# A change to a kernel

A Trainium2 kernel in Tile. Each change is traced through the code before it is run; then its result is given, and at the end why.

## The inputs

From the reference program:

~~~python
kernel_name = 'mk_conv_seq_d2_conv_nchw1024_94f0dd'
~~~

The reference program's inputs, by name, type and shape:

~~~text
x: float32 [4, 1024, 32, 32]
L0_conv_w_qkv: float32 [3072, 1024]
L0_conv_b_qkv: float32 [3072]
L0_conv_q_norm_w: float32 [1024]
L0_conv_k_norm_w: float32 [1024]
L0_conv_w_proj: float32 [1024, 1024]
L0_conv_norm_out_w: float32 [1024]
L1_conv_w1: float32 [256, 1024, 1, 1]
L1_conv_b1: float32 [256]
L1_conv_g1: float32 [256]
L1_conv_be1: float32 [256]
L1_conv_w2: float32 [256, 256, 3, 3]
L1_conv_b2: float32 [256]
L1_conv_g2: float32 [256]
L1_conv_be2: float32 [256]
L1_conv_w3: float32 [1024, 256, 1, 1]
L1_conv_b3: float32 [1024]
L1_conv_g3: float32 [1024]
L1_conv_be3: float32 [1024]
L1_conv_residual_scale: float32 [1]
~~~

## The kernel

This version passes the check below. Parts that the changes do not touch are left out, as marked.

~~~python
from collections import deque
from contextlib import ExitStack
import numpy as np
import concourse.bass as bass
import concourse.tile as tile
from concourse import mybir
from concourse.masks import make_identity
from concourse._compat import with_exitstack
F32 = mybir.dt.float32
AF = mybir.ActivationFunctionType
ALU = mybir.AluOpType
AX = mybir.AxisListType
PSUM = bass.MemoryType.PSUM
DRAM = bass.MemoryType.DRAM
P = 128
B, C, H, W = 4, 1024, 32, 32
N = H * W
NT = C // P
HD = 64
NHP = C // (2 * HD)
CH = 512
NCH = N // CH
FB = P
NFB = C // FB
PL = 256
NPT = PL // P
EPS_RMS = 1e-6
EPS_BN = 1e-5
WQ, WK, WV, WP, W1 = 0, NFB, 2 * NFB, 3 * NFB, 4 * NFB
_COLS = [
# ... lines 31 to 34 left out
COL = {}
# ... lines 36 to 39 left out
NVEC = _at
SWAP = [i ^ 1 for i in range(32)]
NH = NT // 2
NG = NT // 2
QH = P // 4
SUMS = ("S2", "S1", "S3", "S4")
OUTER = ("A11", "A12", "S2", "S3", "S1", "S4", "A22")
TARGET = ("22", "11", "12", "21", "22", "12", "21")
QT = CH // 2
DEN_MIN, DEN_MAX = 1e-9, 1e15
@with_exitstack
def layers_kernel(ctx, tc, x, wblk, w2, w3, vecs, cos, sin, out):
    nc = tc.nc
    flag = ctx.enter_context(tc.tile_pool(name="flag", bufs=1))
    bad = flag.tile([1, 1], mybir.dt.int32, name="bad")
    program(tc, x, wblk, w2, w3, vecs, cos, sin, out, bad)
    shifted = nc.values_load(bad[0:1, 0:1], min_val=0, max_val=P)
    with tc.If(shifted > 0):
        program(tc, x, wblk, w2, w3, vecs, cos, sin, out, None)
@with_exitstack
def program(ctx, tc, x, wblk, w2, w3, vecs, cos, sin, out, bad):
# ... lines 61 to 63 left out
    const = ctx.enter_context(tc.tile_pool(name=f"const{u}", bufs=1))
    dram = ctx.enter_context(tc.tile_pool(name=f"dram{u}", bufs=1, space=DRAM))
    x1d = dram.tile([NT, P, B * N], F32, name=f"x1d{u}")
    h1d = dram.tile([NPT, P, B * N], F32, name=f"h1d{u}")
    ones = const.tile([P, P], F32, name="ones")
    nc.vector.memset(ones, 1.0)
    halves = const.tile([P, QH], F32, name="halves")
# ... lines 71 to 73 left out
    eps_rms = const.tile([P, 1], F32, name="eps_rms")
    nc.vector.memset(eps_rms, EPS_RMS)
    eps_q = const.tile([P, 1], F32, name="eps_q")
    nc.vector.memset(eps_q, HD * EPS_RMS)
    eps_bn = const.tile([P, 1], F32, name="eps_bn")
    nc.vector.memset(eps_bn, EPS_BN)
    vec = const.tile([P, NVEC], F32, name="vec")
    nc.gpsimd.dma_start(vec, vecs)
    def col(name, i=0):
        return vec[:, COL[name] + i : COL[name] + i + 1]
    wqk = const.tile([P, NT], F32, name="wqk")
# ... lines 85 to 87 left out
    wqk_other = const.tile([P, NT], F32, name="wqk_other")
    nc.vector.stream_shuffle(wqk_other, wqk, SWAP)
    alpha = const.tile([P, 1], F32, name="alpha")
    sp = [const.tile([P, 1], F32, name=f"sp{i}") for i in range(5)]
# ... lines 92 to 105 left out
    h2stats = const.tile([P, NPT, B * NCH, nc.vector.BN_STATS_DIM], F32, name="h2stats")
    h1stats = const.tile([P, NPT, B * NCH, nc.vector.BN_STATS_DIM], F32, name="h1stats")
    wd = dram.tile([4 * NG, len(SUMS), P, NH * P], F32, name=f"wd{u}")
    wd2 = dram.tile([4, len(OUTER), len(SUMS), P, CH], F32, name=f"wd2{u}")
    dens = dram.tile([P, CH], F32, name=f"dens{u}")
    inv_d = dram.tile([3 * B, N], F32, name=f"inv_d{u}")
    norms_done = list(range(3 * B))
    with tc.tile_pool(name=f"st{u}", bufs=2) as st, ExitStack() as s:
        tp = s.enter_context(tc.tile_pool(name=f"tp{u}", bufs=1))
        kp = s.enter_context(tc.tile_pool(name=f"kp{u}", bufs=1))
        wring = s.enter_context(tc.tile_pool(name=f"wring{u}", bufs=8))
        tmp = s.enter_context(tc.tile_pool(name=f"tmp{u}", bufs=4))
        big = s.enter_context(tc.tile_pool(name=f"big{u}", bufs=3))
        acc = s.enter_context(tc.tile_pool(name=f"acc{u}", bufs=2))
        inner = s.enter_context(ExitStack())
        kv = inner.enter_context(tc.tile_pool(name=f"kv{u}", bufs=1))
        xp = inner.enter_context(tc.tile_pool(name=f"xp{u}", bufs=1))
        cosT = tp.tile([P, N], F32, tag="cos", name="cosT")
        sinT = tp.tile([P, N], F32, tag="sin", name="sinT")
        def load_tables(queue):
            for i in range(2):
                queue.dma_start(sinT[i::2, :], sin[1 - i :: 2, :])
            queue.dma_start(cosT, cos)
        ident = None
        if bad is None:
            ident = kv.tile([P, P], F32, name="ident")
# ... lines 132 to 136 left out
        def psum_for(stage):
            open_pools.close()
            psum.clear()
            sizes = {
                "proj": [("o1", [P, CH], 4), ("o2", [P, CH], 4)],
                "att": [("sc", [P, 2, CH], 3), ("cx", [P, 2, CH], 1)],
            }[stage]
            for name, shape, bufs in sizes:
                pool = open_pools.enter_context(
                    tc.tile_pool(name=f"{name}{u}{nc.next_id()}", bufs=bufs, space=PSUM, reuse_waits="tile")
                )
                psum[name] = (pool, shape)
        def bank(kind, name):
            pool, shape = psum[kind]
            return pool.tile(shape, F32, tag=kind, name=name)
        def temp(name):
            return tmp.tile([P, CH], F32, tag="tmp", name=name)
        def big_temp(name):
            return big.tile([P, N], F32, tag="big", name=name)
        def load_x(b, c, rows=range(NT), queue=nc.sync):
            for i in rows:
                queue.dma_start(xs[b][:, i, half[c]], x[b, i * P : (i + 1) * P, half[c]])
        def chunk(name):
            return wring.tile([P, NH, P], F32, tag="w", name=name)
        def flat(t):
            return t.rearrange("p a b -> p (a b)")
        def block(base, f, ih, name):
            t = chunk(f"w_{name}")
            nc.sync.dma_start(flat(t), wblk[base + f][:, ih * NH * P : (ih + 1) * NH * P])
            return t
# ... lines 167 to 179 left out
        TT = 0.21
        later, waiting = [], deque()
        pace = {"at": 0, "room": 0.0, "hold": False, "tables": 0.0}
        def spend(cost):
            pace["room"] -= cost
        def after(n, step):
            later.append((pace["at"] + n, step))
        def product_done(share=1.0):
            pace["at"] += share
            pace["room"] = min(pace["room"] + share, 1.2)
            due = [s for at, s in sorted(later, key=lambda e: e[0]) if at <= pace["at"]]
            later[:] = [(at, s) for at, s in later if at > pace["at"]]
            for step in due:
                step()
            while waiting and pace["room"] > 0 and not pace["hold"]:
                next_waiting()
        def next_waiting():
            cost, step = waiting.popleft()
            spend(cost)
            step()
        def rest(leave=0):
            while later or len(waiting) > leave:
                product_done()
        def sums(ts, bs, i):
            at, low = slice(i, i + 2), slice(i + NH, i + NH + 2)
            b11, b12, b21, b22 = (bs[:, r, h] for r in (at, low) for h in half)
            t1, t2, t4 = (t[:, at, :] for t in ts)
            nc.vector.tensor_tensor(t1, b12, b11, ALU.subtract)
            nc.vector.tensor_tensor(t2, b22, t1, ALU.subtract)
            nc.vector.tensor_tensor(b12, b22, b12, ALU.subtract)
            nc.vector.tensor_tensor(t4, b21, t2, ALU.subtract)
        def queue_sums(ts, bs):
            for i in range(0, NH, 2):
                waiting.append((7 * TT, lambda i=i: sums(ts, bs, i)))
        def project(b, base, bs, ts, outs, bias, squares, tag, w1=None):
            right = {
# ... lines 216 to 220 left out
            def product(o, w, name, first, last):
                r = right[name]
                for i in range(NH):
                    nc.tensor.matmul(
                        o, w[:, i, :], r(i), start=first and i == 0, stop=last and i == NH - 1,
                        skip_group_check=True,
                    )
            def take(out, o, c):
                if c is None:
                    nc.scalar.copy(out, o)
                else:
                    nc.scalar.activation(out, o, AF.Identity, bias=col(bias, c))
            def add(out, o, c):
                spend(TT)
                nc.vector.scalar_tensor_tensor(out, o, col(bias, c), out, ALU.add, ALU.add)
            def add_sbuf(out, t):
                spend(TT)
                nc.vector.tensor_tensor(out, t, out, ALU.add)
# ... lines 239 to 282 left out
        def quarters(of, ob, tb, oq, tq, tokens=False):
            if tokens:
                return of[:, 4 * tb + 2 * tq : 4 * tb + 2 * tq + 2, ob * CH + oq * QT : ob * CH + (oq + 1) * QT]
            return of[:, 4 * ob + 2 * oq : 4 * ob + 2 * oq + 2, tb * CH + tq * QT : tb * CH + (tq + 1) * QT]
        def quarter(t, base, k, oq, iq, queue=nc.sync):
            ob, ih = {"A11": (0, 0), "A12": (0, 1), "A22": (1, 1)}.get(OUTER[k], (None, None))
            if ob is None:
                at = base // NT * NG + 2 * oq
                src = wd[at : at + 2, SUMS.index(OUTER[k]), :, iq * QT : (iq + 1) * QT]
            else:
                at = base + ob * NG + 2 * oq
                src = wblk[at : at + 2][:, :, ih * CH + iq * QT : ih * CH + (iq + 1) * QT]
            queue.dma_start(t.rearrange("p (g f) -> p g f", g=2), src.rearrange("g p f -> p g f"))
        def prepare(which, base, k, alloc, queue):
            a11, a12, a21, a22 = a = alloc(f"pre_{which}_{k}")
            for i, t in enumerate(a):
                quarter(t, base, k, i // 2, i % 2, queue)
            def make():
                nc.vector.tensor_tensor(a22, a21, a22, ALU.add)
                nc.vector.tensor_tensor(a21, a11, a21, ALU.subtract)
                nc.vector.tensor_tensor(a11, a22, a11, ALU.subtract)
                nc.vector.tensor_tensor(a12, a12, a11, ALU.subtract)
                for m, t in enumerate((a11, a22, a21, a12)):
                    nc.gpsimd.dma_start(wd2[which, k, m], t)
            return make
# ... lines 308 to 312 left out
            def make():
                nc.vector.tensor_tensor(a22, a21, a22, ALU.add)
                nc.vector.tensor_tensor(a21, a11, a21, ALU.subtract)
                nc.vector.tensor_tensor(a11, a22, a11, ALU.subtract)
                nc.vector.tensor_tensor(a12, a12, a11, ALU.subtract)
                for o, t in enumerate((a11, a22, a21, a12)):
                    nc.gpsimd.dma_start(wd[base // NT * NG + g, o], t)
            return make
        def stay(tile, g):
            return lambda name: [tile[:, 2 * o + g // 2, half[g % 2]] for o in (0, 3, 2, 1)]
# ... lines 323 to 328 left out
            def make():
                nc.vector.tensor_tensor(a22, a21, a22, ALU.add)
                nc.vector.tensor_tensor(a21, a11, a21, ALU.subtract)
                nc.vector.tensor_tensor(a11, a22, a11, ALU.subtract)
                nc.vector.tensor_tensor(a12, a12, a11, ALU.subtract)
                for m, t in enumerate((a11, a22, a21, a12)):
                    nc.gpsimd.dma_start(wd2[which, k, m].rearrange("p (g f) -> p g f", g=2), t)
            return make
        def pieces(name):
            return [flat(chunk(f"w_{name}_{i}")) for i in range(4)]
        def big_pieces(name):
            return [t[:, h] for t in (big_temp(f"{name}_{i}") for i in range(2)) for h in half]
        def inner_sums(right, room, k, part):
            t1, t2, t3, t4 = room(k)
            spend(2 * TT)
            if part == 0:
                nc.vector.tensor_tensor(t1, right(k, 0, 1), right(k, 0, 0), ALU.subtract)
                nc.vector.tensor_tensor(t2, right(k, 1, 1), t1, ALU.subtract)
            else:
                nc.vector.tensor_tensor(t3, right(k, 1, 1), right(k, 0, 1), ALU.subtract)
                nc.vector.tensor_tensor(t4, right(k, 1, 0), t2, ALU.subtract)
        ahead = []
        def project2(b, which, base, right, room, spare, first, dest, tokens, tag, ready):
            n, H2 = f"{tag}_{b}", 0.5
            w, banks_, t_ = {}, {}, {}
            def weights(k):
                w[k] = [chunk(f"w_{n}_{k}_{m}") for m in range(7)]
                for m, t in enumerate(w[k]):
                    if m in (0, 1, 6):
                        quarter(flat(t), base, k, m // 6, m and 1)
                    else:
                        nc.sync.dma_start(flat(t), wd2[which, k, m - 2])
            def mm(o, wt, r, first, last):
                wt = flat(wt).rearrange("p (g i f) -> p g i f", g=2, i=2)
                for q in range(2):
                    for i in range(2):
                        at = dict(start=first and q == 0 and i == 0, stop=last and q == 1 and i == 1)
                        if tokens:
                            nc.tensor.matmul(
                                o[:, q].rearrange("p (g f) -> p g f", g=2), r[:, i, q * P : (q + 1) * P],
                                wt[:, :, i, :], skip_group_check=True, **at,
                            )
                        else:
                            nc.tensor.matmul(o[:, q], wt[:, q, i, :], r[:, i, :], skip_group_check=True, **at)
            def b_(k, iq, tq):
                return right(k, iq, tq)
            def inner(k, part):
                t_[k] = room(k)
                inner_sums(right, room, k, part)
            def bank2(kind, name):
                return bank(kind, name).rearrange("p (q e) -> p q e", q=2)
            def target(k, oq, tq):
                ob, tb = (int(i) - 1 for i in TARGET[k])
                return quarters(dest, ob, tb, oq, tq, tokens)
            def part(k, oq, tq):
                return spare(k, oq, tq) if k > 4 else target(k, oq, tq)
            def add(out, a, b):
                spend(TT)
                nc.vector.tensor_tensor(out, a, b, ALU.add)
            def part_done(k, oq, tq):
                if k > 4:
                    add(target(k, oq, tq), target(k, oq, tq), part(k, oq, tq))
            def add_to(k, oq, tq, o):
                add(part(k, oq, tq), part(k, oq, tq), o)
                part_done(k, oq, tq)
            def whole(c, h):
                ob, tb = (int(i) - 1 for i in c)
                if tokens:
                    return dest[:, 4 * tb + 2 * h : 4 * tb + 2 * h + 2, ob * CH : (ob + 1) * CH]
                return dest[:, 4 * ob + 2 * h : 4 * ob + 2 * h + 2, half[tb]]
            def block_sum(c, other):
                for h in range(2):
                    spend(2 * TT)
                    nc.vector.tensor_tensor(whole(c, h), whole(c, h), whole(other, h), ALU.add)
            def outer_done(k):
                pairs = {1: ["11 22"], 2: ["12 22"], 3: ["21 12"], 4: ["12 22", "22 21"]}
                for pair in pairs.get(k, []):
                    block_sum(*pair.split())
                finished = {1: "11", 4: "22", 5: "12", 6: "21"}
                if k in finished:
                    ready(finished[k])
            def start(k):
                weights(k)
                o = banks_[k] = [bank2("o1", f"p1_{n}_{k}"), None, None]
                mm(o[0], w[k][0], b_(k, 0, 0), True, False)
                nc.scalar.copy(part(k, 0, 0), o[0])
                product_done(H2)
            def second(k):
                o = banks_[k][1] = bank2("o2", f"p2_{n}_{k}")
                mm(o, w[k][1], b_(k, 1, 0), True, True)
                after(2 * H2, lambda: add_to(k, 0, 0, o))
                product_done(H2)
# ... lines 421 to 426 left out
            for k in range(len(OUTER)):
                more = k + 1 < len(OUTER)
                pace["hold"] = tokens and not more
                o = banks_[k][0]
                mm(o, w[k][2], t_[k][1], False, False)
# ... lines 432 to 466 left out
        def qk_proj(b, base, bs, ts, bias, dst, tag, w1=None, two=None, bias_later=False):
            total = acc.tile([P, N], F32, tag="tot", name=f"sq{tag}_{b}")
            seen = set()
            def outs(g):
                return [dst[:, f, h] for f in (g, g + NG) for h in half]
            def squares(at, c, bias=None):
                bias = 0.0 if bias is None else bias
                if c not in seen:
                    seen.add(c)
                    nc.scalar.activation(total[:, half[c]], at, AF.Square, bias=bias)
                    return
                sq = temp(f"sq_{tag}_{b}")
                nc.scalar.activation(sq, at, AF.Square, bias=bias)
                def more():
                    spend(TT)
                    nc.vector.tensor_tensor(total[:, half[c]], total[:, half[c]], sq, ALU.add)
                after(0.5, more)
# ... lines 484 to 486 left out
            def ready(c):
                ob, tb = (int(i) - 1 for i in c)
                for i in range(NG):
                    f = ob * NG + i
                    def done(f=f):
                        at = dst[:, f, half[tb]]
                        if bias and not bias_later:
                            nc.scalar.activation(at, at, AF.Identity, bias=col(bias, f))
                        squares(at, tb, col(bias, f) if bias and bias_later else None)
                    after(0.5 * (i + 1), done)
            project2(b, two[0], base, *two[1:], dst, False, tag, ready)
            return total
        def operand(bs, ts):
            def right(k, iq, tq):
                name = OUTER[k]
                at = slice(2 * iq, 2 * iq + 2), slice(tq * QT, (tq + 1) * QT)
                if name in ("S2", "S1", "A22"):
                    return ts[{"S1": 0, "S2": 1, "A22": 2}[name]][:, at[0], at[1]]
                rb, tb = {"A11": (0, 0), "A12": (1, 0), "S3": (0, 1), "S4": (1, 1)}[name]
                return quarters(bs, rb, tb, iq, tq)
            return right
        def in_place(bs, ts, dest, tokens):
            right = operand(bs, ts)
            def room(k):
                e = [
                    quarters(dest, 1, 0, i, j, tokens) if k < 2 else right(0, i, j)
                    for i in range(2) for j in range(2)
                ]
                if k < 2:
                    e[3 - k] = quarters(dest, 0, 1, 1, 1 - k, tokens)
                    return e[0], e[1], e[2], e[3]
                return e[0], e[1], right(k, 0, 1), e[2 + k % 2]
            def spare(k, oq, tq):
                return right(1, k % 2, 1) if (oq, tq) == (0, 1) else right(1, oq, 0)
            return right, room, spare
        def beside(bs, ts, units, odd):
            def room(k):
                at = 8 + 4 * ((k + odd) % 2)
                return units[at : at + 4]
            def spare(k, oq, tq):
                return units[2 * (k % 2)] if (oq, tq) == (0, 1) else units[4 + 2 * oq]
            return operand(bs, ts), room, spare
        def inverse_rms(total, eps, scale, name, then):
            r = temp(f"rms_{name}")[:, :QT]
            row = inv_d[norms_done.pop(0)]
            def root():
                o = bank("o2" if name in ("q_0", "k_0") else "o1", f"ss_{name}")[:, :QT]
                for q in range(4):
                    nc.tensor.matmul(
                        o[q * QH : (q + 1) * QH, :], ones[:, :QH], total[:, q * QT : (q + 1) * QT],
                        start=True, stop=True,
                    )
                nc.scalar.activation(r, o, AF.Sqrt, bias=eps, scale=scale)
                after(0.5, invert)
            def invert():
                spend(3 * TT)
                nc.vector.reciprocal(r, r)
                nc.gpsimd.dma_start(row.rearrange("(q t) -> q t", q=4), r[::QH, :])
                nc.gpsimd.dma_start(total, row.partition_broadcast(P))
                after(2.5, then)
            after(4, root)
        def rope(b, dst, total, eps, scale, w, tag, biased=True):
            def tables():
                for t in (sinT, cosT):
                    nc.vector.tensor_tensor(t, t, total, ALU.mult)
            def turn(f):
                k, other = dst[:, f, :], big_temp(f"{tag}s_{b}_{f}")
                for i, (t, table) in enumerate(((other, sinT), (k, cosT))):
                    if w is not None:
                        nc.vector.scalar_tensor_tensor(t, k, w[i][:, f : f + 1], table, ALU.mult, ALU.mult)
                    elif biased:
                        nc.vector.tensor_tensor(t, k, table, ALU.mult)
                    else:
                        nc.vector.scalar_tensor_tensor(t, k, col("bq", f), table, ALU.add, ALU.mult)
                for i in range(2):
                    nc.gpsimd.dma_start(dst[i::2, f, :], other[1 - i :: 2, :], accum_op=ALU.add)
                if f == NT - 1 and (b, tag) != (B - 1, "k"):
                    load_tables(nc.gpsimd)
                    pace["tables"] = pace["at"] + 3.7
            def then():
                if pace["at"] < pace["tables"]:
                    after(pace["tables"] - pace["at"], then)
                    return
                waiting.append((4 * TT, tables))
                for f in range(NT):
                    waiting.append((4 * TT, lambda f=f: turn(f)))
            inverse_rms(total, eps, scale, f"{tag}_{b}", then)
        def shifts(q_all, k_all, n, hp, c):
            rows = []
            for j in range(2):
                d = slice(j * HD, (j + 1) * HD)
                row = temp(f"row_{n}_{j}")[0:1, :]
                for t in range(CH // P):
                    sc = bank("sc", f"sm_{n}_{j}_{t}")
                    q = q_all[d, hp, c * CH + t * P : c * CH + (t + 1) * P]
                    for kh in range(N // CH):
                        nc.tensor.matmul(sc[:, kh], q, k_all[d, hp, half[kh]], start=True, stop=True)
                    m = acc.tile([P, 1], F32, tag="m", name=f"m_{n}_{j}_{t}")
                    nc.vector.tensor_reduce(m, sc.rearrange("p a k -> p (a k)"), AX.X, ALU.max, negate=True)
                    o = bank("sc", f"mt_{n}_{j}_{t}")[:, 0]
                    nc.tensor.matmul(o[0:1, :P], m, ident, start=True, stop=True)
                    nc.vector.tensor_copy(row[:, t * P : (t + 1) * P], o[0:1, :P])
                rows.append(row)
            return rows
        def mean_of_v(q_all, c, hp, w, engine=nc.gpsimd):
            cx = q_all[:, hp, half[c]]
            nc.vector.tensor_tensor(cx, cx, w, ALU.mult)
            engine.tensor_scalar(cx, cx, col("bv", hp), None, ALU.add)
        def attention(b, c, q_all, k_all, v, probs_, late, ready, extra, slow, steps_in_all, load_parts, fold, then, own):
            at = half[c]
            sums_, contexts = [], []
            for hp in range(NHP):
                n = f"{b}_{c}_{hp}"
                rows = shifts(q_all, k_all, n, hp, c) if bad is None else None
                probs = []
                for t in range(N // P):
                    p = probs_[:, t]
                    sc = bank("sc", f"sc_{n}_{t}")
                    for keys in (low, high):
                        for j, d in enumerate((low, high)):
                            nc.tensor.matmul(
                                sc[keys, j], k_all[d, hp, t * P + keys.start : t * P + keys.stop], q_all[d, hp, at],
                                start=True, stop=bad is not None,
                            )
                    if bad is None:
                        for j in range(2):
                            nc.tensor.matmul(sc[:, j], ones[0:1, :], rows[j], start=False, stop=True)
                    nc.scalar.activation(p, sc, AF.Exp)
                    if t == (3 if b == 0 else 1) and late:
                        late.pop(0)()
                    if t in (5, 6) and biases:
                        biases.pop(0)()
                    if b == 0 and t == 2 and half_done and half_done[0][0] <= c * NHP + hp:
                        half_done.pop(0)[1]()
                    if t == 1:
                        if b == 0:
                            d_ = own[hp % 4 // 2][:, hp % 2 * 2 : hp % 2 * 2 + 2, :]
                        elif fold and hp % 2 == 0:
                            d_ = fold[hp // 4][:, hp % 4 // 2 * 2 : hp % 4 // 2 * 2 + 2, :]
                        else:
                            d_ = acc.tile([P, 2, CH], F32, tag="tot", name=f"den_{n}")
                    if t == 3:
                        load_parts()
                    if t == 1:
                        nc.vector.tensor_tensor(d_, probs[0], p, ALU.add)
                    elif t > 1:
                        nc.vector.tensor_tensor(d_, d_, p, ALU.add)
                    probs.append(p)
                if (c, hp) == (NCH - 1, NHP - 1):
                    then()
                o = bank("cx", f"cx_{n}")
                for t in range(N // P):
                    for j in range(2):
                        h0 = (2 * hp + j) * HD
                        for i, keys in enumerate((low, high)):
                            nc.tensor.matmul(
                                o[j * HD : (j + 1) * HD, i], v[keys, t, h0 : h0 + HD], probs[t][keys, j],
                                start=(t == 0), stop=(t == N // P - 1),
                            )
                cx = q_all[:, hp, at]
                nc.scalar.copy(cx, o[:, 0])
                if b == 0 and (c, hp) != (NCH - 1, NHP - 1):
                    other = temp(f"cx_{n}")
                    nc.scalar.copy(other, o[:, 1])
                    nc.gpsimd.dma_start(cx, other, accum_op=ALU.add)
                else:
                    contexts.append((cx, o[:, 1]))
                sums_.append(d_)
                if hp % 2 == min(b, 1) or (c, hp) == (NCH - 1, NHP - 1):
                    for r in ready:
                        if b > 0:
                            mean_of_v(q_all, *r)
                        elif (c, hp) == (NCH - 1, NHP - 1):
                            mean_of_v(q_all, *r, nc.vector)
                        else:
                            mean_and_bias(q_all, *r)
                    ready.clear()
                if fold:
                    halve(hp, d_, fold[hp // 4][:, hp % 4 // 2 * 2 : hp % 4 // 2 * 2 + 2, :])
                    if hp % 4 == 3:
                        eights.append((hp + 2, lambda n=n, hp=hp: sum_of_eight(b, n, hp, fold[hp // 4], ready)))
                if half_done and half_done[0][0] <= c * NHP + hp:
                    half_done.pop(0)[1]()
                if slow:
                    slow.pop(0)()
                if waiting:
                    next_waiting()
                slots = NCH * NHP - 1
                if extra and steps_in_all == 0 and hp > 0:
                    extra.pop(0)()
                for _ in range(len(extra) - -(-steps_in_all * max(slots - 1 - c * NHP - hp, 0) // slots) if steps_in_all else 0):
                    extra.pop(0)()
                if contexts:
                    nc.vector.tensor_tensor(contexts[0][0], *contexts.pop(0), ALU.add)
                if eights and eights[0][0] <= c * NHP + hp:
                    eights.pop(0)[1]()
                if hp % 2 == 0 or fold:
                    continue
                if (c, hp) == (NCH - 1, NHP - 1):
                    def last(ds=sums_):
                        last_inverses(b, c, hp, n, sums_of_four(n, ds), ready)
                    if b == 0:
                        after(0.5, last)
                    else:
                        last()
                else:
                    late.append(lambda n=n, hp=hp, ds=sums_: inverses(b, c, hp, n, sums_of_four(n, ds), ready))
                sums_ = []
        def sums_of_four(n, sums_):
            if n == f"0_{NCH - 1}_{NHP - 1}":
                dn = bank("o2", f"dn_{n}")
            else:
                dn = bank("sc", f"dn_{n}")[:, 0]
            for i, d_ in enumerate(sums_):
                for j in range(2):
                    q = slice((2 * i + j) * QH, (2 * i + j + 1) * QH)
                    nc.tensor.matmul(dn[q, :], ones[:, :QH], d_[:, j], start=True, stop=True)
            return dn
        half_done, eights, biases = [], [], []
        def mean_and_bias(q_all, c, hp, w):
            cx = q_all[:, hp, half[c]]
            nc.vector.tensor_tensor(cx, cx, w, ALU.mult)
            biases.append(lambda: nc.scalar.activation(cx, cx, AF.Identity, bias=col("bv", hp)))
        low, high = slice(0, P // 2), slice(P // 2, P)
        def halve(hp, d_, home):
            if hp % 2 == 0:
                nc.gpsimd.dma_start(home[low], home[high], accum_op=ALU.add)
            else:
                nc.gpsimd.dma_start(home[high], d_[high])
                nc.gpsimd.dma_start(home[high], d_[low], accum_op=ALU.add)
        def sum_of_eight(b, n, hp, home, ready):
            dn = bank("sc", f"dn_{n}")[:, 0]
            for i in range(4):
                nc.tensor.matmul(dn[i * QH : (i + 1) * QH, :], halves, home[:, i, :], start=True, stop=True)
            r = temp(f"rec_{n}")
            nc.scalar.copy(r, dn)
            k = 2 * b * NCH * NHP + 2 * (hp - 3)
            few, rows = to_few(n, k, 8, r[:: QH // 2, :])
            def invert():
                nc.vector.reciprocal(few, few)
                nc.sync.dma_start(rows, few)
                for i in range(2):
                    at = k + 4 * i
                    spread(0, hp - 2 + 2 * i, n + f"_{i}", ready, [dens[at : at + 2, :], dens[at + 2 : at + 4, :]])
            half_done.append((hp + 3, invert))
        def to_few(n, k, rows_, r):
            nc.sync.dma_start(dens[k : k + rows_, :], r)
            per = rows_ * CH // P
            few = st.tile([P, 8 * CH // P], F32, tag="few", name=f"few_{n}")[:, :per]
            rows = dens[k : k + rows_, :].rearrange("r (a t) -> (r a) t", t=per)
            nc.sync.dma_start(few, rows)
            return few, rows
        def inverses(b, c, hp, n, dn, ready):
            r = temp(f"rec_{n}")
            k = 2 * ((b * NCH + c) * NHP + hp - 1)
            nc.scalar.copy(r, dn)
            few, rows = to_few(n, k, 4, r[::QH, :])
            def invert():
                nc.vector.reciprocal(few, few)
                nc.sync.dma_start(rows, few)
                spread(c, hp, n, ready, [dens[k + j : k + j + 3 : 2, :] for j in range(2)])
            half_done.append((c * NHP + hp + 2 if b == 0 and (c, hp) != (NCH - 1, NHP - 3) else 0, invert))
        def last_inverses(b, c, hp, n, dn, ready):
            k = 2 * ((b * NCH + c) * NHP + hp - 1)
            r = temp(f"rec_{n}")
            nc.scalar.copy(r, dn)
            nc.vector.reciprocal(r, r)
            nc.gpsimd.dma_start(dens[k : k + 4, :], r[::QH, :])
            spread(c, hp, n, ready, [dens[k + j : k + j + 3 : 2, :] for j in range(2)], nc.gpsimd)
        def spread(c, hp, n, ready, rows, queue=nc.sync):
            w = big_temp(f"inv_{n}")
            for j in range(2):
                queue.dma_start(
                    w[j * HD : (j + 1) * HD, :].rearrange("p (i t) -> p i t", i=2), rows[j].partition_broadcast(HD)
                )
            for i in range(2):
                ready.append((c, hp - 1 + i, w[:, half[i]]))
        def o_norm(b, total, ys):
            def norm(f):
                y = ys[:, f, :]
                nc.vector.scalar_tensor_tensor(y, y, col("ow", f), total, ALU.mult, ALU.mult)
                nc.gpsimd.dma_start(x1d[f, :, b * N : (b + 1) * N], y)
            def then():
                waiting.extend([(2 * TT, lambda f=f: norm(f)) for f in range(NT)])
            inverse_rms(total, eps_rms, 1.0 / C, f"y_{b}", then)
        def last_norm(b, total, ys):
            def norm(f):
                y = ys[:, f, :]
                nc.vector.scalar_tensor_tensor(y, y, col("ow", f), total, ALU.mult, ALU.mult)
                nc.gpsimd.dma_start(y, x[b, f * P : (f + 1) * P, :], accum_op=ALU.add)
                if f == NT - 1:
                    for i in range(NT):
                        nc.gpsimd.dma_start(x1d[i, :, b * N : (b + 1) * N], ys[:, i, :])
            def then():
                waiting.extend([(2 * TT, lambda f=f: norm(f)) for f in range(NT)])
            inverse_rms(total, eps_rms, 1.0 / C, f"y_{b}", then)
        def conv1_weights(name):
            return [[block(W1, f, ih, f"c1_{name}_{f}_{ih}") for ih in range(2)] for f in range(NPT)]
        def conv1(b, f, c, w, ys, then=None):
            o = bank("o2", f"c1_{b}_{c}_{f}")
            for i in range(NT):
                ih, ii = divmod(i, NH)
                nc.tensor.matmul(
                    o, w[f][ih][:, ii, :], ys[:, i, half[c]], start=(i == 0), stop=(i == NT - 1)
                )
                if i == NH - 1:
                    product_done()
            h = temp(f"h1_{b}_{c}_{f}")
            nc.scalar.activation(h, o, AF.Identity, bias=col("b1", f))
            def done():
                keep_h1(b, f, c, h)
                if then is not None:
                    then()
            after(1, done)
            product_done()
        def keep_h1(b, f, c, h):
            nc.vector.bn_stats(h1stats[:, f, b * NCH + c, :], h)
            nc.sync.dma_start(h1d[f, :, b * N + c * CH : b * N + (c + 1) * CH], h)
        def conv1_sums(w):
            (a11, a12), (a21, a22) = w
            s2, s1, s3, s4 = (chunk(f"c1_{o}") for o in SUMS)
            nc.vector.tensor_tensor(s1, a21, a22, ALU.add)
            nc.vector.tensor_tensor(s2, s1, a11, ALU.subtract)
            nc.vector.tensor_tensor(s3, a11, a21, ALU.subtract)
            nc.vector.tensor_tensor(s4, a12, s2, ALU.subtract)
            return s2, s1, s3, s4
        def t_sums(ys, t1, t2, i, steps=range(4)):
            at, low = slice(i, i + 2), slice(i + NH, i + NH + 2)
            b11, b12, b21, b22 = (ys[:, r, h] for r in (at, low) for h in half)
            for out, p, q in [(t1, b12, b11), (t2, b22, t1), (b12, b22, b12), (b21, b21, t2)][steps[0] : steps[-1] + 1]:
                nc.vector.tensor_tensor(out, p, q, ALU.subtract)
        mine = {}
        def four(o, wt, rows, first, last):
            for i in range(NH):
                nc.tensor.matmul(
                    o, wt[:, i, :], rows(i), start=first and i == 0, stop=last and i == NH - 1,
                    skip_group_check=True,
                )
# ... lines 825 to 832 left out
            def done():
                nc.vector.scalar_tensor_tensor(h, o2, col("b1", 0), h, ALU.add, ALU.add)
                keep_h1(b, 0, 0, h)
# ... lines 836 to 853 left out
            def done22():
                nc.vector.tensor_tensor(h22, h22, p5, ALU.add)
                keep_h1(b, 1, 1, h22)
# ... lines 857 to 860 left out
            def done12():
                nc.vector.scalar_tensor_tensor(h12, o2, col("b1", 0), h12, ALU.add, ALU.add)
                keep_h1(b, 0, 1, h12)
# ... lines 864 to 871 left out
        def norm_of(stats, g, be, name):
            mv = st.tile([P, nc.vector.BN_AGGR_DIM], F32, tag="mv", name=f"mv_{name}")
            nc.vector.bn_aggr(mv, stats.rearrange("p a s -> p (a s)"))
            sc = st.tile([P, 1], F32, tag=f"sc{name[0]}", name=f"sc_{name}")
            nc.scalar.activation(sc, mv[:, 1:2], AF.Sqrt, bias=eps_bn)
            nc.vector.reciprocal(sc, sc)
            nc.vector.tensor_tensor(sc, sc, g, ALU.mult)
            sh = st.tile([P, 1], F32, tag=f"sh{name[0]}", name=f"sh_{name}")
            nc.vector.tensor_tensor(sh, mv[:, 0:1], sc, ALU.mult)
            nc.vector.tensor_tensor(sh, be, sh, ALU.subtract)
            return sc, sh
        uw = {}
        def filters():
# ... lines 885 to 887 left out
            def load():
                for dy in range(3):
                    for dx, slot in enumerate((0, 1, 3)):
                        nc.gpsimd.dma_start(
                            raw[dy][:, slot, :].rearrange("p (c f) -> p c f", c=NPT), taps[:, :, 3 * dy + dx, :]
                        )
            steps.append(load)
            two = [tp.tile([P, 2, CH], F32, tag=n, name=f"u2_{n}") for n in ("cos", "sin")]
            def sums_of(g0, g1, g2, new):
                nc.vector.tensor_tensor(new, g0, g2, ALU.add)
                nc.scalar.mul(g1, g1, 0.5)
                nc.vector.scalar_tensor_tensor(g1, new, 0.5, g1, ALU.mult, ALU.add)
                nc.vector.tensor_tensor(new, new, g1, ALU.subtract)
            for dy in range(3):
                r = raw[dy]
                steps.append(lambda r=r: sums_of(r[:, 0], r[:, 1], r[:, 3], r[:, 2]))
            for h in range(2):
                js = slice(2 * h, 2 * h + 2)
                steps.append(lambda h=h, js=js: sums_of(*(raw[dy][:, js] for dy in range(3)), two[h]))
            for i in range(4):
                for j in range(4):
                    uw[i, j] = two[j // 2][:, j % 2] if i == 2 else raw[(0, 1, None, 2)[i]][:, j]
            return steps
        def read_back(b, rows=range(NT), queue=nc.sync):
            for i in rows:
                queue.dma_start(back[b][:, i, :], x1d[i, :, b * N : (b + 1) * N])
        def x_tile(b):
            return xp.tile([P, NT, N], F32, tag="x", name=f"x_{b}")
        def t_tiles(b):
            return [tp.tile([P, NH, CH], F32, tag=f"T{i}", name=f"t{i}_{b}") for i in range(3)]
        def v_room(name):
            return kv.tile([P, N // P, C], F32, tag="v", name=name)
        def units_of(room):
            units = [flat(room[:, i // 2 : i // 2 + 1, :])[:, half[i % 2]] for i in range(16)]
            return [t.rearrange("p (q e) -> p q e", q=2) for t in units]
        def weight_parts(parts, first, step, lag, alloc):
            for i, part in enumerate(parts):
                after(first + i * step, lambda part=part: after(lag, part(alloc, nc.gpsimd)))
        def pieces_of(tile, cols=NCH):
            at = deque(tile[:, i, h] for i in range(tile.shape[1]) for h in half[:cols])
            def alloc(name):
                at.rotate(-4)
                return [at[i] for i in range(-4, 0)]
            return alloc
# ... lines 932 to 938 left out
        def blocks_of(base):
            return [lambda alloc, queue, g=g: prepare_blocks(base, g, alloc, queue) for g in range(NG)]
# ... lines 941 to 963 left out
        for b in range(B):
            units = units_of(room)
            q_all = kv.tile([P, NT, N], F32, tag="q", name=f"q_{b}")
            two2 = None
            if b > 0:
                two2 = [beside(xs[b], ts[b], units, odd) for odd in (1, 0)]
                two2.append(in_place(xs[b], ts[b], room, True))
                ahead.append(two2[1][:2])
            two = (0, *two2[0], False) if b > 0 else None
            if b == 0:
                unused = kp.tile([P, NT, N], F32, tag="k", name="unused")
# ... lines 975 to 982 left out
            k_all = kp.tile([P, NT, N], F32, tag="k", name=f"k_{b}")
            if b > 0:
                ahead.append(two2[2][:2])
            two = (3, *two2[1], False) if b > 0 else None
            if b == 0:
# ... lines 988 to 1004 left out
            def load_parts():
                while todo and len(made) < 2:
                    made.append(todo.pop(0)(pieces, nc.sync))
            extra = [lambda: made.pop(0)()] * len(todo)
            load_parts()
            late, ready, steps_in_all = [], [], len(extra)
            def add_residual(f, b=b - 1):
                nc.gpsimd.dma_start(
                    x1d[f, :, b * N : (b + 1) * N], x[b, f * P : (f + 1) * P, :], accum_op=ALU.add
                )
            slow = [lambda: None] * 3 + [lambda f=f: add_residual(f) for f in range(NT)] if b > 0 else []
            probs_ = xp.tile([P, N // P, 2, CH], F32, tag="x", name=f"p_{b}")
            fold = [None, None]
            own = None
            if b == 0:
                own = [tp.tile([P, NH, CH], F32, tag=t, name=f"den_{b}_{t}") for t in ("T0", "T2")]
            if b > 0:
                fold[0] = [tp.tile([P, NH, CH], F32, tag=t, name=f"den_{b}_{t}") for t in ("T0", "T2")]
            tc_, two = [], []
            def then(b=b, q_all=q_all, tc_=tc_, two=two):
                yt[b] = kp.tile([P, NT, N], F32, tag="k", name=f"y_{b}")
                two += [2, *in_place(q_all, tc_, yt[b], False), False]
                for part in range(2):
                    inner_sums(two[1], two[2], 0, part)
            for c in range(NCH):
                if (b, c) == (B - 1, NCH - 1):
                    extra = filters()
                attention(
                    b, c, q_all, k_all, v, probs_, late, ready, extra, slow, steps_in_all, load_parts, fold[c], then, own
                )
            psum_for("proj")
# ... lines 1036 to 1039 left out
            def means(q_all=q_all, ready=ready):
                for r in ready:
                    mean_of_v(q_all, *r, nc.vector)
# ... lines 1043 to 1045 left out
            if b + 1 < B:
# ... lines 1047 to 1055 left out
                for i in range(0, NH, 2):
                    def queue(b=b, i=i):
                        waiting.append((7 * TT, lambda: sums(ts[b + 1], xs[b + 1], i)))
                    after(3 + 1.5 * (2 * i + 3) + 2, queue)
            else:
# ... lines 1061 to 1065 left out
                def first_sums(i):
                    t2[i] = big_temp(f"t2_1_{i}").rearrange("p (a t) -> p a t", a=2)
                    t_sums(back[1], t1[:, i : i + 2, :], t2[i], i, range(3))
                for i in range(0, NH, 2):
                    after(15 + 3 * i, lambda i=i: waiting.append((5 * TT, lambda: first_sums(i))))
            if b + 1 < B:
                ahead.append(beside(xs[b + 1], ts[b + 1], units_of(room), 1)[:2])
            ty = qk_proj(b, WP, q_all, tc_, None, yt[b], "y", None, two)
            if b + 1 < B:
# ... lines 1075 to 1078 left out
        back[2] = kv.tile([P, NT, N], F32, tag="q", name="back")
# ... lines 1080 to 1104 left out
        if bad is not None:
            dt = temp("dens")
            nc.sync.dma_start(dt, dens)
            lim = [const.tile([P, 1], F32, name=f"lim{i}") for i in range(2)]
# ... lines 1109 to 1114 left out
        vp = s.enter_context(tc.tile_pool(name=f"vp{u}", bufs=1, reuse_waits="tile"))
        hx = s.enter_context(tc.tile_pool(name=f"hx{u}", bufs=3, reuse_waits="tile"))
        pad = [vp.tile([P, H + 2, W + 2], F32, name=f"pad{i}") for i in range(NPT)]
        cols = vp.tile([P, 4, H + 2, W // 2], F32, name="cols")
        for i in range(NPT):
            nc.gpsimd.memset(pad[i], 0.0)
        TR, TC = H // 2, W // 2
        n1, n2, vt, h1, h2 = {}, {}, {}, {}, {}
        def load_h1(b):
            for i in range(NPT):
                h1[b, i] = hx.tile([P, N], F32, tag="hx", name=f"h1l_{b}_{i}")
                nc.sync.dma_start(h1[b, i], h1d[i, :, b * N : (b + 1) * N])
        def fill(b, i):
            nc.scalar.activation(
                pad[i][:, 1 : H + 1, 1 : W + 1], h1[b, i].rearrange("p (a c) -> p a c", a=H), AF.Relu,
                bias=n1[i][1], scale=n1[i][0],
            )
        def differences(out, d, k):
            d0, d1, d2, d3 = d
            p, q, op = (
                (d0, d2, ALU.subtract), (d1, d2, ALU.add), (d2, d1, ALU.subtract), (d1, d3, ALU.subtract)
            )[k]
            nc.vector.tensor_tensor(out, p, q, op)
        def across(i, j):
            d = pad[i].rearrange("p r (c q) -> p q r c", q=2)
            differences(cols[:, j], (d[:, 0, :, :TC], d[:, 1, :, :TC], d[:, 0, :, 1:], d[:, 1, :, 1:]), j)
        def down(b, i, row, j=None):
            if (b, i) not in vt:
                vt[b, i] = vp.tile([P, 4, 4, TR * TC], F32, tag=f"V{b % 2}{i}", name=f"V_{b}_{i}")
            if j is None or isinstance(j, slice):
                js = slice(0, 4) if j is None else j
                d = cols[:, js].rearrange("p j (r q) c -> p q j r c", q=2)
# ... lines 1147 to 1153 left out
        def transform(b, i):
            return [lambda j=j: across(i, j) for j in range(4)] + [lambda r=r: down(b, i, r) for r in range(4)]
        def norm1(f):
            n1[f] = norm_of(h1stats[:, f], col("g1", f), col("be1", f), f"1_{f}")
        def first_channels():
            norm1(0)
            fill(0, 0)
            for js in (slice(1, 3), slice(0, 4, 3)):
                for j in range(4)[js]:
                    across(0, j)
                for row in range(4):
                    down(0, 0, row, js)
            fill(1, 0)
        def other_channels():
            norm1(1)
            fill(0, 1)
            for j in (1, 2, 0, 3):
                across(1, j)
                for r in range(2):
                    down(0, 1, r, j)
            for r in range(2, 4):
                down(0, 1, r)
# ... lines 1176 to 1183 left out
        ps = s.enter_context(tc.tile_pool(name=f"ps2{u}", bufs=8, space=PSUM, reuse_waits="tile"))
        banks, nq = {}, {}
        def uv(b, f, h, which, i):
            for o, j in zip(banks[b, f, h], (1, 2) if which == 0 else (0, 3)):
                for r in range(2):
                    nc.tensor.matmul(
                        o[:, r * TR * TC : (r + 1) * TR * TC],
                        uw[2 * h + r, j][:, i * PL + f * P : i * PL + (f + 1) * P], vt[b, i][:, 2 * h + r, j],
                        start=which == 0 and i == 0 and r == 0, stop=which == 1 and i == NPT - 1 and r == 1,
                        skip_group_check=True,
                    )
        def start_banks(b, f, h):
            banks[b, f, h] = [ps.tile([P, CH], F32, tag="mm", name=f"c2{q}_{b}_{f}_{h}") for q in "xy"]
        def copies(b, f, h):
            out = []
            for q, o in zip("xy", banks[b, f, h]):
                t = temp(f"c2{q}_{b}_{f}_{h}")
                nc.scalar.copy(t, o)
                out.append(t)
            banks[b, f, h] += out
        def outputs(b, f, h):
            ox, oy, m1, m2 = banks[b, f, h]
            n = nq[h] = acc.tile([P, 2, CH], F32, tag="tot", name=f"n_{b}_{f}_{h}")
# ... lines 1207 to 1228 left out
        h2_all = kp.tile([P, NT, N], F32, tag="k", name="h2")
# ... lines 1230 to 1232 left out
        def x1_home(f):
            if f % 4 not in homes:
                if f % 4 < 2:
                    t = vp.tile([P, B, N], F32, tag=f"V0{f % 4}", name=f"x1_{f}")
                    homes[f % 4] = [t[:, b] for b in range(B)]
                else:
                    homes[f % 4] = []
                    for tag in (("T0", "T1"), ("T2", "cos", "sin"))[f % 4 - 2]:
                        t = tp.tile([P, 2 if tag[0] == "T" else 1, N], F32, tag=tag, name=f"x1_{f}_{tag}")
                        homes[f % 4] += [t[:, i] for i in range(t.shape[1])]
            return homes[f % 4]
        def load_x1(f):
            for b in range(B):
                x1[f, b] = x1_home(f)[b]
                nc.sync.dma_start(x1[f, b], x1d[f, :, b * N : (b + 1) * N])
        due = None
        for b in range(B):
# ... lines 1250 to 1283 left out
            if b == 0 and bad is not None:
                o = ps.tile([P, CH], F32, tag="mm", name="fit")
# ... lines 1286 to 1291 left out
        h3s = [vp.tile([P, B, N], F32, tag=f"V1{i}", name=f"h3_{i}") for i in range(2)]
        def residual(f, b, sc, at):
            h = h3s[f % 2][:, b, at]
            nc.vector.scalar_tensor_tensor(h, h, sc, x1[f, b][:, at], ALU.mult, ALU.add)
        def finish(f, b, sh, at):
            h = h3s[f % 2][:, b, at]
            nc.scalar.activation(h, h, AF.Relu, bias=sh)
            nc.sync.dma_start(out[b, f * P : (f + 1) * P, at], h)
        norms = {}
        whole = slice(0, N)
        for f in range(NT):
            if f > 0 and f + 2 < NT:
                load_x1(f + 2)
            stats = st.tile([P, B * NCH, nc.vector.BN_STATS_DIM], F32, tag="s3", name=f"s3_{f}")
            os = [ps.tile([P, CH], F32, tag="mm", name=f"c3_{f}_{i}") for i in range(B * NCH)]
# ... lines 1307 to 1309 left out
            for i, k in order:
# ... lines 1311 to 1319 left out
                nc.vector.bn_stats(stats[:, i, :], h)
                if f > 0 and 1 <= i < 1 + B:
                    residual(f - 1, i - 1, norms[f - 1][0], whole)
                if f > 0 and 2 <= i < 2 + B:
                    finish(f - 1, i - 2, norms[f - 1][1], whole)
            sc, sh = norms[f] = norm_of(stats, col("g3", f), col("be3", f), f"3_{f}")
# ... lines 1326 to 1351 left out
def _blocks(w):
    o, i = w.shape
    return w.reshape(o // FB, FB, i // P, P).transpose(0, 3, 2, 1).reshape(o // FB, P, -1)
def kernel(**inputs):
# ... lines 1356 to 1360 left out
    def cols(v):
        return v.reshape(-1, P).T
# ... lines 1363 to 1383 left out
    for name, v in given.items():
        v = np.ascontiguousarray(v)
        arrays[f"in_{name}_dram"] = v
        args.append(nc.dram_tensor(f"in_{name}_dram", v.shape, mybir.dt.from_np(v.dtype), kind="ExternalInput").ap())
    args.append(nc.dram_tensor("out_0_dram", (B, C, N), F32, kind="ExternalOutput").ap())
# ... lines 1389 to 1393 left out
~~~

## The check

Each version is built for the chip and then run in the instruction-level simulator with its race detector on. The run must end, and the outputs must be finite and agree with the reference within bounds. A version can fail by a data race, a semaphore race, a deadlock, NaN or inf, wrong values, a read of memory that it has not written, or a refusal by the build. The simulator fills memory that was never written with NaN and refuses most reads of bytes that still belong to an earlier tile. Tile gives a tile its slot at its first write; tiles of one tag take their slots in the order in which the code first writes them, while other ready work may be reordered; a deadlock over slots is found when the kernel is built. The race detector takes semaphore waits and drains, with what follows from them, as order. Queue order serves between TensorE's matmuls and transposes, except in the row-tile case below; on another engine it does not order a compute instruction's write after an earlier compute instruction's read, whatever the distance. It also counts as data races, when nothing orders them, two engines on one PSUM bank and 32-partition quadrant, reads included; two matmuls from different row tiles of one tiling mode into one bank and quadrant; and two Pool instructions in which different Q7 cores both read or both write the same 16 partitions, the cores being counted from each operand's start partition. A wait on an engine's compute instruction covers its earlier compute instructions. Most reads of SBUF or PSUM bytes last written under another tensor's name are refused, padding included.

## Change 1, to the kernel above

~~~diff
--- before.py
+++ after.py
@@ -612,7 +612,7 @@
                         for j in range(2):
                             nc.tensor.matmul(sc[:, j], ones[0:1, :], rows[j], start=False, stop=True)
                     nc.scalar.activation(p, sc, AF.Exp)
-                    if t == (3 if b == 0 else 1) and late:
+                    if t == (3 if b == 0 and (c, hp) != (NCH - 1, NHP - 2) else 1) and late:
                         late.pop(0)()
                     if t in (5, 6) and biases:
                         biases.pop(0)()
~~~

### Trace

1. Single hunk, in `attention`: the trip on which `late.pop(0)()` runs. For b=0 it was t=3 everywhere; now at (c, hp) == (NCH-1, NHP-2) = (1, 6) it is t=1. NHP = 1024/128 = 8 and NCH = 2. Touched indirectly: the `sc` PSUM tag (dn), `tmp` (rec), `few`, `dens` rows, `big` (inv), and the lists `half_done`, `ready`, `biases`.

2. What is in `late` at (1, 6)? At odd hp=5 the code appends `inverses(b, c, hp, n, sums_of_four(n, ds), ready)`, so the entry covers hp 4 and 5. Can dn read sums that hp 6 overwrites? `own[hp % 4 // 2][:, hp % 2 * 2 : ...]` gives hp 4 -> own[0][:,0:2], hp 5 -> own[0][:,2:4], hp 6 -> own[1][:,0:2]. The index closes this.

3. Does the `sc` ring (3 slots) still turn? First writes become sc_0, sc_1, dn, sc_2. The dn slot is freed by `nc.scalar.copy(r, dn)`, issued just after the exp of t=1. That copy needs the matmuls on own[0], written by VectorE adds of hp 4 and 5. Nothing there waits on hp 6, so no cycle arises. The rec temp moves two trips earlier and is freed by the DMA of `to_few`. No operand or shape is new.

4. When does the appended `invert` run? Its threshold is `c * NHP + hp + 2 if b == 0 and (c, hp) != (NCH - 1, NHP - 3) else 0`; here hp = 5 = NHP-3 and c = 1, so it is 0. The tests are `b == 0 and t == 2 and half_done and half_done[0][0] <= c * NHP + hp`, and one near the end of the hp trip.
 Before: append at t=3, the t=2 test already past, so the pop came at the end of hp 6.
 After: append at t=1, so the t=2 test of the same hp sees 0 <= 14.
 Is another entry ahead of it? The hp 3 entry was made at (1, 4) with threshold 8+3+2 = 13 and popped at (1, 5), t=2. The list holds only the new entry, so `invert` now runs at t=2 of hp 6.

5. What does that do to `ready`? `spread` appends two items, hp 4 and 5. `ready` already holds hp 2 and 3, from the pop at (1, 5), t=2, since for b=0 it is served only at even hp or the last one. At the end of hp 6, `hp % 2 == min(b, 1)` holds (0 == 0), and the loop serves four items instead of two.
 The old order put this loop before the end-of-trip `half_done` pop, so hp 4 and 5 waited for hp 7, where `mean_of_v(q_all, *r, nc.vector)` adds the bias at once.

6. Which branch serves them now? At (1, 6) with b=0 the `else` runs: `mean_and_bias`, which multiplies and then does `biases.append(...)`. The list gets hp 2, 3, 4, 5.
 Who drains it? `if t in (5, 6) and biases: biases.pop(0)()`: two per hp. Earlier pairs, for example queued at the end of (0, 4), go at t=5,6 of the next hp, so the list was empty before. At (1, 7) the entries for hp 2 and 3 go. Those for hp 4 and 5 remain, and hp 7 is the last trip of b=0.

7. Is there a later drain before q_0 is consumed? The printed `means` goes over `ready` only; hp 4 and 5 have left it. Lines 1036-1039 and 1043-1045 are left out and are not guessed at. The only printed drain is in `attention`, so the two closures run at b=1, c=0, hp=0, t=5 and 6.
 By then the printed `ty = qk_proj(b, WP, q_all, tc_, ...)` has been traced for b=0. It reads q_0 channels of hp 4 and 5, tokens 512-1023, without `bv`: 256 of 1024 input channels. The data is finite, and the dependency keeps the late activation after those reads.

8. Does the late write hang the build? `q` has bufs=1 in `kv`; q_1 gets its slot at its first write, after q_0's release, and the release waits for all accessors, including the two late activations. These need only q_0 and `vec`, nothing of q_1, so they are ready once the y projection is done with q_0 and may be scheduled ahead of q_1's write. A cycle arises only if ScalarE order is held as traced, with the exps of b=1 in front; that remains possible.

9. Is the loss visible? `bv` is added after softmax averaging, where contexts are small, and the y projection is RMS-normalised, so missing biases would be amplified into `x1d` for half of batch 0's tokens. Only a zero `bv` would hide it.

10. Weighing: no race or space fault was found. Certain on the printed lines is that two bias additions slip past the projection. Forecast: wrong values first, with a build-time slot deadlock on q_0/q_1 as the alternative.

Verdict before the run: it gives wrong values (chance of passing: 7 in 100).

### Result

The version deadlocked.

~~~text
DeadlockException: Deadlock detected!
Tile q_1_3928 (needed by I-3949, InstTensorCopy from kernel.py::414) is waiting for a slot of tag 'q' of pool 'kvf' (bufs=1); all of that tag's slots are held by q_0_199.
Tile w_q_1_1_3_3983 (needed by I-3990, InstDMACopy from kernel.py::360) is waiting for a slot of tag 'w' of pool 'wringf' (bufs=8); all of that tag's slots are held by w_q_1_0_2_3932, w_q_1_0_3_3933, w_q_1_0_4_3934, w_q_1_0_5_3935, w_q_1_0_6_3936, w_q_1_1_0_3980, w_q_1_1_1_3981, w_q_1_1_2_3982.
If the tiles on a line above must be live at the same time, raise bufs= for their tag or give some of them another tag.
  line 1389, in kernel: with tile.TileContext(nc) as tc:
~~~

## Trying a fix

Steps 6 to 8 found this: two closures left in `biases` still write q_0, so q_0_199 holds the only slot that q_1_3928 needs. The w_q_1 line likely follows from that stall. A repair must keep `invert` of hp 5 behind hp 6's `ready` loop.

~~~diff
--- before.py
+++ after.py
@@ -617,5 +617,5 @@
                     if t in (5, 6) and biases:
                         biases.pop(0)()
-                    if b == 0 and t == 2 and half_done and half_done[0][0] <= c * NHP + hp:
+                    if b == 0 and t == 2 and (c, hp) != (NCH - 1, NHP - 2) and half_done and half_done[0][0] <= c * NHP + hp:
                         half_done.pop(0)[1]()
                     if t == 1:
~~~

The `late` pop stays at t=1 of (1, 6), but `invert` runs again from the test at the end of that trip. Hp 4 and 5 then reach `ready` after its loop and hp 7 serves them through `mean_of_v`, leaving `biases` empty. The hp 3 entry went at (1, 5), so nothing else is held back. The remaining risk is the earlier `sc`, `tmp` and `few` tiles; they wait on nothing of hp 6, so it is small. Chance of passing: 92 in 100.

The patched version passed the check.

The run confirms that with hp 5's `invert` held behind hp 6's `ready` loop the program builds and agrees with the reference; the patched version was not run on a chip. The patch cures the fault for the check. It keeps the `late` pop at t=1 and gives up only the earlier `invert` that the change had brought along unasked. Whether the `w` line was a consequence alone was not tested apart from this. The try's "must" was too strict: draining all four closures of `biases` before the y projection reads q_0 would also leave no late accessor on q_0. That was not tried.

## Why change 1 failed

The rule is that a slot is released only after every accessor of its tile. `kv` is opened with bufs=1, and the leftover activations on q_0 are traced in batch 1's attention, after the first write of q_1. They likely stand behind q_1's `nc.scalar.copy` and the exps on ScalarE.

Before the change the append came at t=3, after the t=2 test, so hp 4 and 5 reached `ready` behind its loop.

On a chip. The build stops while the instructions are being ordered, so no program exists and nothing reaches a chip.

On a chip. The build stops while the instructions are being ordered, so no program exists and nothing reaches a chip.

The trace in hindsight. Steps 4 to 7 reach the two leftover closures with correct counts. Step 8 named the deadlock but ranked it too low: it says the late activations "may be scheduled ahead of q_1's write" and leaves the cycle as "possible". It took being ready as enough, without setting the place of those activations against the writes that need the slot.

The printed code showed that place in the traced order. The projection's `nc.scalar.copy(part(k, 0, 0), o[0])` writes q_1 early in batch 1, and the leftovers are popped only at t=5 and 6 of the following attention, after exps of scores that matmuls computed from q_1.

Step 10 also ranks badly: wrong values need a finished program, while the slot wait stops the build earlier. That two bias additions slip past the projection holds in the traced order, but forecasting wrong values from it was premature. How visible the loss would be, step 9's question, was never run.

To carry over. When a change moves a pop or append of deferred steps, count what each list still holds at the end of the batch. If a leftover touches a tile after the first write of the tile that takes its slot (with bufs=1, the next tile of the tag), look for a slot deadlock at build before weighing wrong values.
